# A change to a kernel

A Trainium2 kernel in Tile for eight cores. Each change is traced through the code before it is run; then its result is given, and at the end why.

## The inputs

From the reference program:

~~~python
kernel_name = 'mk_seq_preln_d1_jaxref_r4_bbffd6'
~~~

The reference program's inputs, by name, type and shape, before any split over the cores:

~~~text
L0_attn_hidden_states: bfloat16 [16, 1024, 256]
L0_attn_in_proj_w: bfloat16 [1024, 256]
L0_attn_conv_w: bfloat16 [512, 1, 4]
L0_attn_conv_b: bfloat16 [512]
L0_attn_x_proj_w: bfloat16 [192, 128]
L0_attn_dt_proj_w: bfloat16 [512, 16]
L0_attn_dt_proj_b: bfloat16 [512]
L0_attn_A_log: bfloat16 [512, 16]
L0_attn_Dskip: bfloat16 [512]
L0_attn_out_proj_w: bfloat16 [256, 512]
L0_ffn_w_gate: bfloat16 [704, 256]
L0_ffn_w_up: bfloat16 [704, 256]
L0_ffn_w_down: bfloat16 [256, 704]
~~~

## The kernel

This version passes the check below. Lines that stand in the diff are not repeated here, as marked.

~~~python
import concourse.bass as bass
import concourse.tile as tile
from concourse import mybir
ACT = mybir.ActivationFunctionType
ALU = mybir.AluOpType
AX = mybir.AxisListType
F32 = mybir.dt.float32
BF = mybir.dt.bfloat16
I16 = mybir.dt.int16
I32 = mybir.dt.int32
T = 512
NT = T // 128
NJ = T // 32
NC = 4
H, N, D, DM, FI = 4, 16, 128, 256, 704
EPS = 1e-5
GROUPS = [list(range(8))]
ALL8 = ("core_a", "core_b", "hbm")
def input_shard_spec():
    return {
        "L0_attn_hidden_states": (ALL8, None, None),
        "L0_ffn_w_gate": (ALL8, None),
        "L0_ffn_w_up": (ALL8, None),
        "L0_ffn_w_down": (ALL8, None),
    }
def kernel(tc, ins, outs):
    nc = tc.nc
    V, G, S, PE = nc.vector, nc.gpsimd, nc.scalar, nc.tensor
    hs = ins["L0_attn_hidden_states"]
    out = outs[0]
    with (
        tc.sbuf_pool(name="const", bufs=1) as cp,
        tc.sbuf_pool(name="wload", bufs=1) as wl,
        tc.sbuf_pool(name="big", bufs=2) as big,
        tc.sbuf_pool(name="work", bufs=2) as wk,
        tc.sbuf_pool(name="ssm", bufs=2) as sp,
        tc.psum_pool(name="pmm", bufs=4) as pmm,
        tc.psum_pool(name="pb", bufs=3) as pb,
# ... lines 39 to 44 stand in the diff
            return pmm.tile([128, 1024], BF, name="mm", tag="mm")
        def copy(dst, src):
# ... lines 47 to 57 stand in the diff
        nc.scalar.dma_start(out=cw[:], in_=ins["L0_attn_conv_w"][:, :, :].rearrange("(h p) o k -> p h (o k)", p=128))
        xw = cp.tile([96, 2, 128], BF, name="xw")
        nc.scalar.dma_start(out=xw[:], in_=ins["L0_attn_x_proj_w"][:, :].rearrange("(a p) k -> p a k", p=96))
        dtw = cp.tile([128, H, 16], BF, name="dtw")
        nc.scalar.dma_start(out=dtw[:], in_=ins["L0_attn_dt_proj_w"][:, :].rearrange("(h p) k -> p h k", p=128))
        alog = cp.tile([128, H, N], BF, name="alog")
        nc.scalar.dma_start(out=alog[:], in_=ins["L0_attn_A_log"][:, :].rearrange("(h p) k -> p h k", p=128))
        cb = cp.tile([128, H], BF, name="cb")
        dtb = cp.tile([128, H], BF, name="dtb")
        dsk = cp.tile([128, H], BF, name="dsk")
        with nc.allow_non_contiguous_dma(reason="small per-channel vectors"):
            nc.scalar.dma_start(out=cb[:], in_=ins["L0_attn_conv_b"][:].rearrange("(h p) -> p h", p=128))
# ... lines 70 to 77 stand in the diff
        wdn = wl.tile([128, 176], BF, name="wdn")
        nc.sync.dma_start(out=wdn[:], in_=ins["L0_ffn_w_down"][:, :].rearrange("m (s f) -> (m s) f", s=4))
        ident = cp.tile([128, 128], BF, name="ident")
        G.memset(ident[:], 0.0)
        G.affine_select(out=ident[:], in_=ident[:], compare_op=ALU.not_equal, fill=1.0,
                        base=0, pattern=[[-1, 128]], channel_multiplier=1)
        neghalf = cp.tile([128, 8], F32, name="neghalf")
        G.memset(neghalf[:], -0.5)
        m32 = cp.tile([128, 32], BF, name="m32")
        G.memset(m32[:], 0.0)
        for g in range(4):
            G.affine_select(out=m32[:], in_=m32[:], compare_op=ALU.not_equal, fill=1.0,
# ... lines 90 to 105 stand in the diff
            V.tensor_scalar(mm.bitcast(I32), vv.bitcast(I32), 0x7F800000, None, ALU.bitwise_and)
# ... lines 107 to 138 stand in the diff
        xwt = cp.tile([128, 192], BF, name="xwt")
        dtwt = cp.tile([16, H, 128], BF, name="dtwt")
        wot = cp.tile([128, H, 2, 128], BF, name="wot")
        dd = cp.tile([128, H, 128], BF, name="dd")
        def transposes(srcs, parts, dst):
            p = srcs[0].shape[0]
            ps = bank_bf()
            for i, s in enumerate(srcs):
# ... lines 147 to 153 stand in the diff
                       wct[:, h].rearrange("p a b c -> p (a b c)"))
        def layernorm(src, dst):
            st = wk.tile([128, NT, 6], F32, name="lnst")
            mv = wk.tile([128, NT, 2], F32, name="lnmv")
# ... lines 158 to 291 stand in the diff
                    for h in range(H):
# ... lines 293 to 338 stand in the diff
                    for kb in range(2):
# ... lines 340 to 389 stand in the diff
~~~

## The check

Each version is built for the chip and then run in the instruction-level simulator with its race detector on. The run must end, and the outputs must be finite and agree with the reference within bounds. A version can fail by a data race, a semaphore race, a deadlock, NaN or inf, wrong values, a read of memory that it has not written, or a refusal by the build. The simulator fills memory that was never written with NaN and refuses most reads of bytes that still belong to an earlier tile. Tile gives a tile its slot at its first write; tiles of one tag take their slots in the order in which the code first writes them, while other ready work may be reordered; a deadlock over slots is found when the kernel is built.

## Change 1, to the kernel above

~~~diff
--- before.py
+++ after.py
@@ -39,6 +39,13 @@
         tc.psum_pool(name="py", bufs=1) as py,
         tc.tile_pool(name="dram", bufs=2, space=bass.MemoryType.DRAM) as dp,
     ):
+        live = [0]
+        def take(k):
+            while live[0] + k > 4:
+                yield
+            live[0] += k
+        def give(k):
+            live[0] -= k
         def bank_f32(shape):
             return pmm.tile(shape, F32, name="mmf", tag="mm")
         def bank_bf():
@@ -47,11 +54,11 @@
             S.activation(dst, src, ACT.Copy)
         def load_x(c):
             b, q = divmod(c, 2)
-            x = big.tile([128, NT, DM], BF, name="x", tag="x", bufs=2)
+            x = big.tile([128, NT, DM], BF, name="x", tag="x", bufs=3)
             nc.sync.dma_start(out=x[:], in_=hs[b, q * T:(q + 1) * T, :].rearrange("(a p) k -> p a k", p=128))
             return x
         x0 = load_x(0)
-        win = cp.tile([128, 8, DM], BF, name="win")
+        win = sp.tile([128, 8, DM], BF, name="win", tag="s4", bufs=3)
         wsrc = ins["L0_attn_in_proj_w"][:, :].rearrange("(a p) k -> p a k", p=128)
         nc.sync.dma_start(out=win[:, 0:4], in_=wsrc[:, 0:4])
         cw = cp.tile([128, H, 4], BF, name="cw")
@@ -70,8 +77,8 @@
             nc.scalar.dma_start(out=dtb[:], in_=ins["L0_attn_dt_proj_b"][:].rearrange("(h p) -> p h", p=128))
             nc.scalar.dma_start(out=dsk[:], in_=ins["L0_attn_Dskip"][:].rearrange("(h p) -> p h", p=128))
         nc.sync.dma_start(out=win[:, 4:8], in_=wsrc[:, 4:8])
-        wo = cp.tile([128, 2, 512], BF, name="wo")
-        nc.sync.dma_start(out=wo[:], in_=ins["L0_attn_out_proj_w"][:, :].rearrange("(a p) k -> p a k", p=128))
+        wo = sp.tile([128, 2, 1024], BF, name="wo", tag="cc", bufs=2)
+        nc.sync.dma_start(out=wo[:, :, 0:512], in_=ins["L0_attn_out_proj_w"][:, :].rearrange("(a p) k -> p a k", p=128))
         wgu = wl.tile([88, 2, DM], BF, name="wgu")
         nc.sync.dma_start(out=wgu[:, 0, :], in_=ins["L0_ffn_w_gate"][:, :])
         nc.sync.dma_start(out=wgu[:, 1, :], in_=ins["L0_ffn_w_up"][:, :])
@@ -90,16 +97,16 @@
                             base=-32 * g, pattern=[[-1, 32]], channel_multiplier=1)
         mask = cp.tile([128, 32, N], BF, name="mask")
         G.tensor_copy(mask[:], m32[:].unsqueeze(2).to_broadcast([128, 32, N]))
-        def quant_w(dst, src, nb, p):
+        def quant_w(dst, src, nb, p, half):
             x3 = src.rearrange("p (b i) -> p b i", i=16)
-            sc = wl.tile([128, 32], F32, name="qsc")
-            inv = wl.tile([128, 32], F32, name="qinv")
+            sc = wl.tile([128, 16], F32, name="qsc")
+            inv = wl.tile([128, 16], F32, name="qinv")
             V.tensor_reduce(sc[0:p, 0:nb], x3, AX.X, ALU.max, apply_absolute_value=True)
             V.tensor_scalar(sc[0:p, 0:nb], sc[0:p, 0:nb], 1.0 / 6.0, 1e-12, ALU.mult, ALU.max)
             V.reciprocal(inv[0:p, 0:nb], sc[0:p, 0:nb])
             V.tensor_scalar(inv[0:p, 0:nb], inv[0:p, 0:nb], 1.0 - 2.0 ** -22, None, ALU.mult)
-            v = wl.tile([128, 512], F32, name="qv")
-            m = wl.tile([128, 512], F32, name="qm")
+            v = wl.tile([128, 256], F32, name="qv")
+            m = wl.tile([128, 256], F32, name="qm")
             vv, mm = v[0:p, 0:nb * 16], m[0:p, 0:nb * 16]
             v3 = vv.rearrange("p (b i) -> p b i", i=16)
             V.tensor_tensor(v3, x3, inv[0:p, 0:nb].unsqueeze(2).to_broadcast([p, nb, 16]), ALU.mult)
@@ -107,32 +114,44 @@
             V.tensor_scalar(mm, mm, 1.0, 6291456.0, ALU.max, ALU.mult)
             V.tensor_tensor(vv, vv, mm, ALU.add)
             V.tensor_tensor(vv, vv, mm, ALU.subtract)
+            if half:
+                V.tensor_scalar(sc[0:p, 0:nb], sc[0:p, 0:nb], 0.5, None, ALU.mult)
             V.tensor_tensor(dst.rearrange("p (b i) -> p b i", i=16), v3,
                             sc[0:p, 0:nb].unsqueeze(2).to_broadcast([p, nb, 16]), ALU.mult)
         def quant_a(dst, src, nb, last):
             x3 = src.rearrange("p (b i) -> p b i", i=16)
             x4 = src.rearrange("p (b r j) -> p b r j", r=8, j=2)
-            sc = wk.tile([128, 64], F32, name="asc")
-            inv = wk.tile([128, 64], F32, name="ainv")
-            sc2 = wk.tile([128, 64, 2], BF, name="asc2")
-            inv2 = wk.tile([128, 64, 2], BF, name="ainv2")
+            sc = wk.tile([128, 64], F32, name="asc", bufs=3)
+            inv = wk.tile([128, 64], F32, name="ainv", bufs=3)
+            sc2 = wk.tile([128, 64, 2], BF, name="asc2", bufs=3)
+            inv2 = wk.tile([128, 64, 2], BF, name="ainv2", bufs=3)
             V.tensor_reduce(sc[:, 0:nb], x3, AX.X, ALU.max, apply_absolute_value=True)
+            yield
             V.tensor_scalar(sc[:, 0:nb], sc[:, 0:nb], 1.0 / 6.0, 1e-12, ALU.mult, ALU.max)
+            yield
             V.reciprocal(inv[:, 0:nb], sc[:, 0:nb])
+            copy(sc2[:, 0:nb, :], sc[:, 0:nb].unsqueeze(2).to_broadcast([128, nb, 2]))
+            yield
             V.tensor_copy(inv2[:, 0:nb, :], inv[:, 0:nb].unsqueeze(2).to_broadcast([128, nb, 2]))
-            copy(sc2[:, 0:nb, :], sc[:, 0:nb].unsqueeze(2).to_broadcast([128, nb, 2]))
-            v = wk.tile([128, 1024], BF, name="av")
-            m = wk.tile([128, 1024], BF, name="am")
+            yield
+            v = wk.tile([128, 1024], BF, name="av", bufs=2)
+            m = wk.tile([128, 1024], BF, name="am", bufs=2)
             vv, mm = v[:, 0:nb * 16], m[:, 0:nb * 16]
             v4 = vv.rearrange("p (b r j) -> p b r j", r=8, j=2)
             V.tensor_tensor(v4, x4, inv2[:, 0:nb, :].unsqueeze(2).to_broadcast([128, nb, 8, 2]), ALU.mult)
+            yield
             V.tensor_scalar(mm.bitcast(I16), vv.bitcast(I16), 0x7F80, None, ALU.bitwise_and)
+            yield
             V.tensor_scalar(mm, mm, 1.0, 96.0, ALU.max, ALU.mult)
+            yield
             V.tensor_tensor(vv, vv, mm, ALU.add)
+            yield
             V.tensor_tensor(vv, vv, mm, ALU.subtract)
+            yield
             E = V if last else G
             E.tensor_tensor(dst.rearrange("p (b r j) -> p b r j", r=8, j=2), v4,
                             sc2[:, 0:nb, :].unsqueeze(2).to_broadcast([128, nb, 8, 2]), ALU.mult)
+            yield
         aneg = cp.tile([128, H * N], F32, name="aneg")
         wct = cp.tile([128, H, 4, 2, 128], BF, name="wct")
         wzt = cp.tile([128, H, 2, 128], BF, name="wzt")
@@ -147,7 +166,7 @@
                 PE.transpose(ps[0:parts, i * p:(i + 1) * p], s, ident[0:p, 0:p])
             copy(dst, ps[0:parts, 0:len(srcs) * p])
         def prep_conv(h):
-            ws = wl.tile([128, 4, DM], BF, name="ws", bufs=2)
+            ws = sp.tile([128, 8, DM], BF, name="ws", tag="sc", bufs=2)
             for k in range(4):
                 V.tensor_scalar(ws[:, k, :], win[:, h, :], cw[:, h, k:k + 1], None, ALU.mult)
             transposes([ws[:, k, kb * 128:(kb + 1) * 128] for k in range(4) for kb in range(2)], 128,
@@ -158,134 +177,227 @@
             rs = wk.tile([128, NT], F32, name="lnrs")
             for i in range(NT):
                 V.bn_stats(st[:, i, :], src(i))
-                V.bn_aggr(mv[:, i, :], st[:, i, :])
+                if i:
+                    V.bn_aggr(mv[:, i - 1, :], st[:, i - 1, :])
+                if i % 2:
+                    yield
+            V.bn_aggr(mv[:, NT - 1, :], st[:, NT - 1, :])
+            yield
             V.tensor_scalar(rs[:], mv[:, :, 1], EPS, None, ALU.add)
+            yield
             G.tensor_tensor(rs[:], rs[:], neghalf[:, 0:NT], ALU.pow)
+            yield
+            yield
+            yield
             for i in range(NT):
                 V.tensor_scalar(dst(i), src(i), mv[:, i, 0:1], rs[:, i:i + 1], ALU.subtract, ALU.mult)
+                if i % 2:
+                    yield
         xnt_of = {}
-        def front_ln(c, x):
-            xn = wk.tile([128, NT, DM], BF, name="xn")
-            layernorm(lambda i: x[:, i, :], lambda i: xn[:, i, :])
+        fr = {}
+        def g_front(c):
+            first = c == 0
+            x = x0 if first else load_x(c)
+            xn = wk.tile([128, NT, DM], BF, name="xn", bufs=1)
+            yield from layernorm(lambda i: x[:, i, :], lambda i: xn[:, i, :])
+            if first:
+                prep_conv(0)
             xnt = big.tile([128, 2, 3 + T], BF, name="xnt", tag="xnt", bufs=2)
             if c % 2 == 0:
                 G.memset(xnt[:, :, 0:3], 0.0)
             else:
                 G.tensor_copy(xnt[:, :, 0:3], xnt_of[c - 1][:, :, T:T + 3])
+            yield from take(1)
             ps = bank_bf()
             for kb in range(2):
                 for i in range(NT):
                     PE.transpose(ps[:, (kb * NT + i) * 128:(kb * NT + i + 1) * 128], xn[:, i, kb * 128:(kb + 1) * 128], ident[:])
+            yield
             copy(xnt[:, :, 3:3 + T], ps[:].rearrange("p (a b) -> p a b", a=2))
+            give(1)
             xnt_of[c] = xnt
-            return xnt
-        def front(c, x, xnt):
-            xhs, zss, ccs, deltas = [], [], [], []
+            yield
+            xhs, zss, ccs, deltas, dus = [], [], [], [], []
             for h in range(H):
-                if c == 0:
+                if first and h:
                     prep_conv(h)
-                xh = big.tile([128, T], BF, name="xh", tag="xh", bufs=6)
-                xhs.append(xh)
+                if h % 2 == 0:
+                    yield from take(2)
                 ps = bank_f32([128, 512])
                 for k in range(4):
                     for kb in range(2):
                         PE.matmul(ps[:], wct[:, h, k, kb, :], xnt[:, kb, k:k + 512],
                                   start=(k == 0 and kb == 0), stop=(k == 3 and kb == 1))
-                S.activation(xh[:], ps[:], ACT.Silu, bias=cb[:, h:h + 1])
-            if c == 0:
+                    if k == 1:
+                        yield
+                xh = big.tile([128, T], BF, name="xh", tag="xh", bufs=8)
+                xhs.append((xh, ps))
+                yield
+                if h % 2:
+                    for hh in (h - 1, h):
+                        S.activation(xhs[hh][0][:], xhs[hh][1][:], ACT.Silu, bias=cb[:, hh:hh + 1])
+                    give(2)
+                    yield
+            xhs = [a for a, _ in xhs]
+            if first:
                 transposes([win[:, 4 + h, kb * 128:(kb + 1) * 128] for h in range(H) for kb in range(2)], 128,
                            wzt[:].rearrange("p a b c -> p (a b c)"))
                 transposes([xw[:, a, :] for a in range(2)], 128, xwt[:])
                 transposes([dtw[:, h, :] for h in range(H)], 16, dtwt[:].rearrange("p a b -> p (a b)"))
+                transposes([wo[:, a, hh * 128:(hh + 1) * 128] for hh in range(H) for a in range(2)], 128,
+                           wot[:].rearrange("p a b c -> p (a b c)"))
+            pss = []
             for h in range(H):
-                zs = big.tile([128, T], BF, name="zs", tag="zs", bufs=6)
-                zss.append(zs)
+                if h % 2 == 0:
+                    yield from take(2)
                 ps = bank_f32([128, 512])
                 for kb in range(2):
                     PE.matmul(ps[:], wzt[:, h, kb, :], xnt[:, kb, 3:515], start=(kb == 0), stop=(kb == 1))
-                S.activation(zs[:], ps[:], ACT.Silu)
-            bt = big.tile([128, NJ * N], BF, name="bt", tag="bt", bufs=2)
+                pss.append(ps)
+                if h % 2:
+                    yield
+                    for hh in (h - 1, h):
+                        zs = big.tile([128, T], BF, name="zs", tag="zs", bufs=8)
+                        zss.append(zs)
+                        S.activation(zs[:], pss[hh][:], ACT.Silu)
+                    give(2)
+                    yield
+            bt = big.tile([128, NJ * N], BF, name="bt", tag="bt", bufs=1)
+            yield from take(1)
             ps = bank_f32([128, 512])
             for h in range(H):
                 for j in range(NJ):
                     PE.matmul(ps[32 * h:32 * h + 32, j * N:(j + 1) * N], xhs[h][:, 32 * j:32 * j + 32],
                               xwt[:, h * 48 + 16:h * 48 + 32], start=True, stop=True)
+                if h % 2:
+                    yield
             copy(bt[:], ps[:, 0:NJ * N])
-            bds = []
+            give(1)
+            yield
+            bds = [big.tile([128, 4, 32, N], BF, name="bd", tag="bd", bufs=8) for _ in range(4)]
+            def blockdiag(j2):
+                E = V if first else G
+                E.tensor_tensor(bds[j2 // 2][:, (j2 % 2) * 2:(j2 % 2) * 2 + 2],
+                                mask[:].unsqueeze(1).to_broadcast([128, 2, 32, N]),
+                                bt[:].rearrange("p (j n) -> p j n", n=N)[:, 2 * j2:2 * j2 + 2].unsqueeze(2).to_broadcast([128, 2, 32, N]),
+                                ALU.mult)
+            for hp in range(0, H, 2):
+                dtrs, pts = [], []
+                for h in (hp, hp + 1):
+                    yield from take(2)
+                    pd = bank_f32([128, 512])
+                    PE.matmul(pd[0:16, :], xwt[:, h * 48:h * 48 + 16], xhs[h][:], start=True, stop=True)
+                    pc = bank_f32([128, 512])
+                    PE.matmul(pc[0:16, :], xwt[:, h * 48 + 32:h * 48 + 48], xhs[h][:], start=True, stop=True)
+                    yield
+                    dtr = wk.tile([16, T], BF, name="dtr", bufs=2)
+                    copy(dtr[:], pd[0:16, :])
+                    cr = wk.tile([16, T], BF, name="cr", bufs=2)
+                    copy(cr[:], pc[0:16, :])
+                    give(2)
+                    c_d = dp.tile([16, T], BF, name="c_d", bufs=8)
+                    nc.sync.dma_start(out=c_d[:, :], in_=cr[:])
+                    ccs.append(c_d)
+                    dtrs.append(dtr)
+                    blockdiag(h * 2)
+                    yield
+                yield from take(2)
+                for h, dtr in zip((hp, hp + 1), dtrs):
+                    pt = bank_f32([128, 512])
+                    PE.matmul(pt[:], dtwt[:, h, :], dtr[:], start=True, stop=True)
+                    pts.append(pt)
+                blockdiag(hp * 2 + 1)
+                yield
+                for h, pt in zip((hp, hp + 1), pts):
+                    delta = big.tile([128, T], BF, name="delta", tag="delta", bufs=8)
+                    S.activation(delta[:], pt[:], ACT.Softplus, bias=dtb[:, h:h + 1])
+                    deltas.append(delta)
+                give(2)
+                yield
+                for h in (hp, hp + 1):
+                    du = wk.tile([128, T], BF, name="du", bufs=4)
+                    E = V if first else G
+                    E.tensor_tensor(du[:], deltas[h][:], xhs[h][:], ALU.mult)
+                    dus.append(du)
+                blockdiag(hp * 2 + 3)
+                yield
+            dut = big.tile([128, NJ, 128], BF, name="dut", tag="dut", bufs=2)
             for half in range(2):
-                js = slice(half * 8, half * 8 + 8)
-                bd = big.tile([128, 8, 32, N], BF, name="bd", tag="bd", bufs=3)
-                bds.append(bd)
-                E = V if c == 0 else G
-                E.tensor_tensor(bd[:],
-                                mask[:].unsqueeze(1).to_broadcast([128, 8, 32, N]),
-                                bt[:].rearrange("p (j n) -> p j n", n=N)[:, js].unsqueeze(2).to_broadcast([128, 8, 32, N]),
-                                ALU.mult)
-            dut = big.tile([128, NJ, 128], BF, name="dut", tag="dut", bufs=2)
-            dus = []
-            for h in range(H):
-                pd = bank_f32([128, 512])
-                PE.matmul(pd[0:16, :], xwt[:, h * 48:h * 48 + 16], xhs[h][:], start=True, stop=True)
-                dtr = wk.tile([16, T], BF, name="dtr", bufs=2)
-                copy(dtr[:], pd[0:16, :])
-                pc = bank_f32([128, 512])
-                PE.matmul(pc[0:16, :], xwt[:, h * 48 + 32:h * 48 + 48], xhs[h][:], start=True, stop=True)
-                cr = wk.tile([16, T], BF, name="cr")
-                copy(cr[:], pc[0:16, :])
-                c_d = dp.tile([16, T], BF, name="c_d", bufs=8)
-                nc.sync.dma_start(out=c_d[:, :], in_=cr[:])
-                ccs.append(c_d)
-                pt = bank_f32([128, 512])
-                PE.matmul(pt[:], dtwt[:, h, :], dtr[:], start=True, stop=True)
-                delta = big.tile([128, T], F32, name="delta", tag="delta", bufs=6)
-                S.activation(delta[:], pt[:], ACT.Softplus, bias=dtb[:, h:h + 1])
-                deltas.append(delta)
-                du = wk.tile([128, T], BF, name="du", bufs=4)
-                E = V if c == 0 else G
-                E.tensor_tensor(du[:], delta[:], xhs[h][:], ALU.mult)
-                dus.append(du)
-            for half in range(2):
+                yield from take(1)
                 ps = bank_bf()
                 for h in range(H):
                     for jj in range(8):
                         j = half * 8 + jj
                         PE.transpose(ps[32 * h:32 * h + 32, jj * 128:(jj + 1) * 128], dus[h][:, 32 * j:32 * j + 32], ident[:])
+                    if h % 2:
+                        yield
                 copy(dut[:, half * 8:half * 8 + 8, :].rearrange("p a b -> p (a b)"), ps[:])
-            return dict(x=x, xh=xhs, zs=zss, cc=ccs, delta=deltas, bd=bds, dut=dut, yz=[])
+                give(1)
+                yield
+            fr[c] = dict(x=x, xh=xhs, zs=zss, cc=ccs, delta=deltas, bd=bds, dut=dut, yz=[])
         carry = [cp.tile([128, H * N], BF, name=f"carry{b}") for b in range(2)]
         NG = 4
-        def scan_head(c, f, h):
+        NTILE = NC * H * N
+        LAE, LAF, LAC, LAY = 4, 2, 1, 2
+        da_of, bp_of, cc_of, s4_of, sc_of, y_of = {}, {}, {}, {}, {}, {}
+        def where(i):
+            c, r = divmod(i, H * N)
+            h, n = divmod(r, N)
+            return c, h, n
+        def emit_cc(slot):
+            c, h, n = where(slot * NG)
+            cc = sp.tile([128, NG, T], BF, name="cc", tag="cc", bufs=2)
+            nc.sync.dma_start(out=cc[:], in_=fr[c]["cc"][h][n:n + NG, :].unsqueeze(0).to_broadcast([128, NG, T]))
+            cc_of[slot] = cc
+        def emit_exp(i):
+            c, h, n = where(i)
+            da = sp.tile([128, T], F32, name="da", bufs=LAE + 2)
+            S.activation(da[:], fr[c]["delta"][h][:], ACT.Exp, scale=aneg[:, h * N + n:h * N + n + 1])
+            da_of[i] = da
+        def emit_fill(i):
+            c, h, n = where(i)
+            bd, dut = fr[c]["bd"], fr[c]["dut"]
+            bp = pb.tile([128, T], F32, name="bp")
+            for j in range(NJ):
+                PE.matmul(bp[:, 32 * j:32 * j + 32], dut[32 * h:32 * h + 32, j, :], bd[j // 4][32 * h:32 * h + 32, j % 4, :, n],
+                          start=True, stop=True)
+            bp_of[i] = bp
+        def emit_scan(i):
+            c, h, n = where(i)
             b, q = divmod(c, 2)
-            y = py.tile([128, T], F32, name="y")
-            bd, dut = f["bd"], f["dut"]
-            for g in range(N // NG):
-                cc = sp.tile([128, NG, T], BF, name="cc", bufs=2)
-                nc.sync.dma_start(out=cc[:], in_=f["cc"][h][g * NG:(g + 1) * NG, :].unsqueeze(0).to_broadcast([128, NG, T]))
-                s4 = sp.tile([128, NG, T], BF, name="s4", bufs=2)
-                for k in range(NG):
-                    n = g * NG + k
-                    hn = h * N + n
-                    da = sp.tile([128, T], F32, name="da", bufs=4)
-                    S.activation(da[:], f["delta"][h][:], ACT.Exp, scale=aneg[:, hn:hn + 1])
-                    bp = pb.tile([128, T], F32, name="bp")
-                    for j in range(NJ):
-                        PE.matmul(bp[:, 32 * j:32 * j + 32], dut[32 * h:32 * h + 32, j, :], bd[j // 8][32 * h:32 * h + 32, j % 8, :, n],
-                                  start=True, stop=True)
-                    V.tensor_tensor_scan(s4[:, k, :], da[:], bp[:], 0.0 if q == 0 else carry[b][:, hn:hn + 1], ALU.mult, ALU.add)
-                if q == 0:
-                    copy(carry[b][:, h * N + g * NG:h * N + (g + 1) * NG], s4[:, :, T - 1])
-                sc = sp.tile([128, NG, T], BF, name="sc", bufs=2)
-                G.tensor_tensor(sc[:], s4[:], cc[:], ALU.mult)
-                for k in range(NG):
-                    PE.matmul(y[:], ident[:], sc[:, k, :], start=(g == 0 and k == 0), stop=False)
-            PE.matmul(y[:], dd[:, h, :], f["xh"][h][:], start=False, stop=True)
-            yz = big.tile([128, T], BF, name="yz", tag="yz", bufs=6)
-            V.tensor_tensor(yz[:], y[:], f["zs"][h][:], ALU.mult)
-            f["yz"].append(yz)
-        def back(c, f):
+            slot, k = divmod(i, NG)
+            if k == 0:
+                s4_of[slot] = sp.tile([128, NG, T], BF, name="s4", tag="s4", bufs=3)
+            s4 = s4_of[slot]
+            hn = h * N + n
+            V.tensor_tensor_scan(s4[:, k, :], da_of.pop(i)[:], bp_of.pop(i)[:], 0.0 if q == 0 else carry[b][:, hn:hn + 1], ALU.mult, ALU.add)
+        def emit_prod(slot):
+            c, h, n = where(slot * NG)
+            b, q = divmod(c, 2)
+            s4 = s4_of.pop(slot)
+            if q == 0:
+                copy(carry[b][:, h * N + n:h * N + n + NG], s4[:, :, T - 1])
+            sc = sp.tile([128, NG, T], BF, name="sc", tag="sc", bufs=2)
+            G.tensor_tensor(sc[:], s4[:], cc_of.pop(slot)[:], ALU.mult)
+            sc_of[slot] = sc
+        def emit_y(slot, k):
+            c, h, n = where(slot * NG + k)
+            if n == 0:
+                y_of[c, h] = py.tile([128, T], F32, name="y")
+            y = y_of[c, h]
+            PE.matmul(y[:], ident[:], sc_of[slot][:, k, :], start=(n == 0), stop=False)
+            if n == N - 1:
+                PE.matmul(y[:], dd[:, h, :], fr[c]["xh"][h][:], start=False, stop=True)
+        def emit_yz(c, h):
+            yz = big.tile([128, T], BF, name="yz", tag="yz", bufs=5)
+            V.tensor_tensor(yz[:], y_of.pop((c, h))[:], fr[c]["zs"][h][:], ALU.mult)
+            fr[c]["yz"].append(yz)
+        def g_back(c):
+            f = fr[c]
             last = c == NC - 1
-            x2 = big.tile([128, NT, DM], F32, name="x2", tag="x2", bufs=2)
+            x2 = big.tile([128, NT, DM], F32, name="x2", tag="x2", bufs=1)
             for i2 in range(NT // 2):
+                yield from take(1)
                 ps = bank_f32([128, 2, DM])
                 for a in range(2):
                     i = 2 * i2 + a
@@ -293,46 +405,66 @@
                         PE.matmul(ps[:, a, :], f["yz"][h][:, i * 128:(i + 1) * 128], wot[:, h].rearrange("p a b -> p (a b)"),
                                   start=(h == 0), stop=False)
                     PE.matmul(ps[:, a, :], ident[:], f["x"][:, i, :], start=False, stop=True)
+                yield
                 copy(x2[:, 2 * i2:2 * i2 + 2, :], ps[:])
-            xn2 = wk.tile([128, NT, DM], BF, name="xn2", bufs=1)
-            layernorm(lambda i: x2[:, i, :], lambda i: xn2[:, i, :])
-            xq = wk.tile([128, NT, DM], BF, name="xq", bufs=1)
-            quant_a(xq[:].rearrange("p a k -> p (a k)"), xn2[:].rearrange("p a k -> p (a k)"), 64, last)
+                give(1)
+            yield
+            xn2 = wk.tile([128, NT, DM], BF, name="xn2", tag="xnq", bufs=2)
+            yield from layernorm(lambda i: x2[:, i, :], lambda i: xn2[:, i, :])
+            xq = wk.tile([128, NT, DM], BF, name="xq", tag="xnq", bufs=2)
+            yield from quant_a(xq[:].rearrange("p a k -> p (a k)"), xn2[:].rearrange("p a k -> p (a k)"), 64, last)
+            yield from take(1)
             ps = bank_bf()
             for kb in range(2):
                 for i in range(NT):
                     PE.transpose(ps[:, (kb * NT + i) * 128:(kb * NT + i + 1) * 128], xq[:, i, kb * 128:(kb + 1) * 128], ident[:])
-            xqt = big.tile([128, 2, T], BF, name="xqt", tag="xqt", bufs=2)
+            yield
+            xqt = big.tile([128, 2, T], BF, name="xqt", tag="xqt", bufs=1)
             copy(xqt[:].rearrange("p a b -> p (a b)"), ps[:])
+            give(1)
             f["x2"], f["xqt"] = x2, xqt
+            yield
         wall = cp.tile([128, 8, 608], BF, name="wall")
-        def ffn_weights():
+        def g_weights():
             mine = wl.tile([128, 608], BF, name="mine")
-            V.memset(mine[:], 0.0)
+            G.memset(mine[:], 0.0)
             wq = wl.tile([88, 2, DM], BF, name="wq")
-            quant_w(wq[:].rearrange("p a k -> p (a k)"), wgu[:].rearrange("p a k -> p (a k)"), 32, 88)
+            for a in range(2):
+                quant_w(wq[:, a, :], wgu[:, a, :], 16, 88, a == 0)
+                yield
             wdq = wl.tile([128, 176], BF, name="wdq")
-            quant_w(wdq[:], wdn[:], 11, 128)
+            quant_w(wdq[:], wdn[:], 11, 128, False)
+            yield
+            yield from take(1)
             ps = bank_bf()
             for a in range(2):
                 for kb in range(2):
                     o = (a * 2 + kb) * 88
                     PE.transpose(ps[:, o:o + 88], wq[:, a, kb * 128:(kb + 1) * 128], ident[0:88, 0:88])
+            yield
             copy(mine[:, 0:352], ps[:, 0:352])
+            give(1)
+            yield from take(1)
             ps = bank_bf()
             for fb in range(2):
                 PE.transpose(ps[0:88, fb * 128:(fb + 1) * 128], wdq[:, fb * 88:(fb + 1) * 88], ident[:])
+            yield
             copy(mine[0:88, 352:608].rearrange("p (s f m) -> p f s m", s=4, f=2),
                  ps[0:88, 0:256].rearrange("p (f m s) -> p f s m", f=2, s=4))
+            give(1)
+            yield
+            yield
             with tc.collective(replica_groups=GROUPS, shared_outs=[wall[:]], sems=1) as cc:
                 (recv,) = cc.sems
                 inc = cc.remote_dma_broadcast_einops(wall[:], mine[:], remote_sem=recv, repeat="R p f -> S p R f")
                 cc.wait_inc(recv, inc, acquire=[wall[:]])
-        def ffn_tile(c, f, i):
+            yield
+        def g_ffn(c, i):
+            f = fr[c]
             last = c == NC - 1
             b, q = divmod(c, 2)
-            hh = wk.tile([128, 2, 352], BF, name="hh")
-            for half in range(2):
+            hh = wk.tile([128, 2, 352], BF, name="hh", bufs=2)
+            def mm(half):
                 gp = bank_f32([128, 4, 88])
                 up = bank_f32([128, 4, 88])
                 for a, ps in ((0, gp), (1, up)):
@@ -340,50 +472,127 @@
                         o = (a * 2 + kb) * 88
                         PE.matmul(ps[:], f["xqt"][:, kb, i * 128:(i + 1) * 128], wall[:, half * 4:half * 4 + 4, o:o + 88],
                                   start=(kb == 0), stop=(kb == 1))
-                hg = wk.tile([128, 352], BF, name="hg")
-                S.activation(hg[:], gp[:].rearrange("p a b -> p (a b)"), ACT.Silu)
-                V.tensor_tensor(hh[:, half, :], hg[:], up[:].rearrange("p a b -> p (a b)"), ALU.mult)
-            hq = wk.tile([128, FI], BF, name="hq")
-            quant_a(hq[:], hh[:].rearrange("p a b -> p (a b)"), 44, last)
+                return gp, up
+            for half in range(2):
+                yield from take(2)
+                gp, up = mm(half)
+                yield
+                th = wk.tile([128, 352], F32, name="th", bufs=2)
+                ub = wk.tile([128, 352], BF, name="ub", bufs=2)
+                S.activation(th[:], gp[:].rearrange("p a b -> p (a b)"), ACT.Tanh)
+                copy(ub[:], up[:].rearrange("p a b -> p (a b)"))
+                yield
+                sg = wk.tile([128, 352], BF, name="sg", bufs=2)
+                V.scalar_tensor_tensor(sg[:], th[:], 1.0, gp[:].rearrange("p a b -> p (a b)"), ALU.add, ALU.mult)
+                give(2)
+                yield
+                V.tensor_tensor(hh[:, half, :], sg[:], ub[:], ALU.mult)
+            yield
+            hq = wk.tile([128, FI], BF, name="hq", bufs=2)
+            yield from quant_a(hq[:], hh[:].rearrange("p a b -> p (a b)"), 44, last)
+            if not last:
+                yield
+            yield from take(1)
             ps = bank_bf()
             for k in range(8):
                 PE.transpose(ps[0:88, k * 128:(k + 1) * 128], hq[:, k * 88:(k + 1) * 88], ident[:])
-            hqt = wk.tile([88, 8, 128], BF, name="hqt")
+            yield
+            hqt = wk.tile([88, 8, 128], BF, name="hqt", bufs=2)
             copy(hqt[:].rearrange("p a b -> p (a b)"), ps[0:88, :])
+            give(1)
+            yield
+            yield from take(1)
             ps = bank_f32([128, 8, 32])
             for k in range(8):
                 PE.matmul(ps[:], hqt[:, k, :], wall[0:88, :, 352 + k * 32:352 + (k + 1) * 32], start=(k == 0), stop=(k == 7))
-            if i % 2 == 0:
-                f["o"] = big.tile([128, 2, DM], BF, name="o", tag="o", bufs=2)
-            o = f["o"]
-            V.tensor_tensor(o[:, i % 2, :], ps[:].rearrange("p a b -> p (a b)"), f["x2"][:, i, :], ALU.add)
-            if i % 2 == 1:
-                every = big.tile([128, 8, 2 * DM], BF, name="every", tag="every", bufs=1)
-                with tc.collective(replica_groups=GROUPS, shared_outs=[every[:]], sems=1) as cc:
-                    (recv,) = cc.sems
-                    inc = cc.remote_dma_broadcast_einops(every[:], o[:].rearrange("p a k -> p (a k)"), remote_sem=recv, repeat="R p f -> S p R f")
-                    cc.wait_inc(recv, inc, acquire=[every[:]])
-                dst = out[:, :, :].rearrange("(r b) (q a p) k -> b q a p r k", b=2, q=2, p=128)[b, q]
-                for a in range(2):
-                    nc.sync.dma_start(out=dst[i - 1 + a], in_=every[:].rearrange("p r (a k) -> p r a k", a=2)[:, :, a, :])
-        xnt = front_ln(0, x0)
-        fr = {0: front(0, x0, xnt)}
-        S.activation(aneg[:], alog[:].rearrange("p h n -> p (h n)"), ACT.Exp)
-        V.tensor_scalar(aneg[:], aneg[:], -1.0, None, ALU.mult)
-        for h in range(H):
-            V.tensor_scalar(dd[:, h, :], ident[:], dsk[:, h:h + 1], None, ALU.mult)
-        for c in range(NC):
+            yield
+            o = big.tile([128, DM], BF, name="o", tag="o", bufs=2)
+            V.tensor_tensor(o[:], ps[:].rearrange("p a b -> p (a b)"), f["x2"][:, i, :], ALU.add)
+            give(1)
+            yield
+            yield
+            every = big.tile([128, 8, DM], BF, name="every", tag="every", bufs=2)
+            with tc.collective(replica_groups=GROUPS, shared_outs=[every[:]], sems=1) as cc:
+                (recv,) = cc.sems
+                inc = cc.remote_dma_broadcast_einops(every[:], o[:], remote_sem=recv, repeat="R p f -> S p R f")
+                cc.wait_inc(recv, inc, acquire=[every[:]])
+            dst = out[:, :, :].rearrange("(r b) (q a p) k -> b q a p r k", b=2, q=2, p=128)[b, q]
+            nc.sync.dma_start(out=dst[i], in_=every[:])
+            yield
+        def run(*gens):
+            gens = list(gens)
+            while gens:
+                for g in list(gens):
+                    if next(g, "end") == "end":
+                        gens.remove(g)
+        ET = mybir.EngineType
+        with tc.manual_schedule(engines={ET.PE, ET.Activation, ET.DVE, ET.Pool}):
+            run(g_front(0))
+            S.activation(aneg[:], alog[:].rearrange("p h n -> p (h n)"), ACT.Exp)
+            V.tensor_scalar(aneg[:], aneg[:], -1.0, None, ALU.mult)
             for h in range(H):
-                scan_head(c, fr[c], h)
-                if c == 0 and h == 0:
-                    ffn_weights()
-                    transposes([wo[:, a, hh * 128:(hh + 1) * 128] for hh in range(H) for a in range(2)], 128,
-                               wot[:].rearrange("p a b c -> p (a b c)"))
-                if c > 0:
-                    ffn_tile(c - 1, fr[c - 1], h)
-                if h == 1 and c + 1 < NC:
-                    xx = load_x(c + 1)
-                    fr[c + 1] = front(c + 1, xx, front_ln(c + 1, xx))
-            back(c, fr[c])
-        for i in range(NT):
-            ffn_tile(NC - 1, fr[NC - 1], i)
+                V.tensor_scalar(dd[:, h, :], ident[:], dsk[:, h:h + 1], None, ALU.mult)
+            for s_ in range(LAC):
+                emit_cc(s_)
+            for i in range(LAE):
+                emit_exp(i)
+            for i in range(LAF):
+                emit_fill(i)
+            PER = H * N
+            active, ffn_wait, later = [("w", g_weights())], [], []
+            front = None
+            def side(reps):
+                if ffn_wait and sum(1 for t, _ in active if t == "f") < 2:
+                    active.append(("f", g_ffn(*ffn_wait.pop(0))))
+                blocked = bool(ffn_wait) or any(t == "f" for t, _ in active)
+                for a in list(active):
+                    if a[0] == "b" and blocked:
+                        continue
+                    for _ in range(2 if a[0] == "b" else reps):
+                        if a in active and next(a[1], "end") == "end":
+                            active.remove(a)
+            for i in range(NTILE + LAY * NG + 1):
+                c, pos = divmod(i, PER)
+                if pos == 0 and c + 1 < NC:
+                    front = g_front(c + 1)
+                while pos >= PER - LAE - 4 and front is not None:
+                    if next(front, "end") == "end":
+                        front = None
+                    else:
+                        side(1)
+                if i < NTILE:
+                    if i % NG == 0 and i // NG + LAC < NTILE // NG:
+                        emit_cc(i // NG + LAC)
+                    if i + LAE < NTILE:
+                        emit_exp(i + LAE)
+                    if i + LAF < NTILE:
+                        emit_fill(i + LAF)
+                    emit_scan(i)
+                for fn in later:
+                    fn()
+                later = []
+                ys, yk = divmod(i - LAY * NG, NG)
+                if 0 <= ys < NTILE // NG:
+                    emit_y(ys, yk)
+                    yc, yh, yn = where(ys * NG + yk)
+                    if yn == N - 1:
+                        def fin(yc=yc, yh=yh):
+                            emit_yz(yc, yh)
+                            if yh == H - 1:
+                                def seq(yc=yc):
+                                    yield
+                                    yield from g_back(yc)
+                                    ffn_wait.extend((yc, t) for t in range(NT))
+                                active.append(("b", seq()))
+                        later.append(fin)
+                if i < NTILE and i % NG == NG - 1:
+                    emit_prod(i // NG)
+                if front is not None and pos >= 4:
+                    if next(front, "end") == "end":
+                        front = None
+                side(1 + i % 2)
+            while active or ffn_wait or later:
+                for fn in later:
+                    fn()
+                later = []
+                side(1)
~~~

### Trace

1. Hunks in order.
   - `take`/`give`: a trace-time counter of `mm` banks, limit 4.
   - Tag `x` goes to 3 slots; `win` moves into tag `s4`, `wo` into `cc`, `ws` into `sc`.
   - `quant_w` works on 256 columns with a `half` flag; `quant_a` and `layernorm` become generators.
   - `g_front`: `xh`, `zs`, `delta` get 8 slots (`delta` now BF), `bt` 1, `bd` 8 quarter tiles.
   - The scan is split into `emit_*` functions; `yz` has 5 slots, `x2` and `xqt` 1.
   - `g_weights` and `g_ffn` use tanh in place of Silu; `every` is 2 slots of [128, 8, DM].
   - The driver runs under `manual_schedule` for four engines.

2. Bank accounting. Does any generator hold banks while it waits in `take`? In `g_front`, `g_back`, `g_weights` and `g_ffn` each `take` is followed by its own `give` before the next `take`, so no hold-and-wait exists. Each `give` stands after the last emitted read; for example `give(2)` in `g_ffn` follows `V.scalar_tensor_tensor(sg...)`, the second reader of `gp`, and the copy of `up`. `prep_conv(1)` takes an uncounted bank while `ps` of h=0 is live: ps0, prep, ps1 make 3 of 4, with no other generator running. PSUM is 4+3+1 = 8 banks.

3. Shared tags at start. Each of `win`, `ws` and `wo` is 4096 bytes, as are `s4`, `sc` and `cc`. The last reads of `win` and `wo` are transposes in `g_front(0)`, before the first `emit_cc`. `wo` is written in 0:512 and read only to `hh*128+128` = 512. `ws` is written for k 0..3 and read for the same.

4. Scan slots in program order. `da`: trip i emits exp i+4 before scan i, so 5 live of 6. `bp`: i, i+1, i+2 are 3 of 3. `cc`: slot s+1 is allocated at trip 4s, and slot s-1 ended at `emit_prod` on trip 4s-1, so 2 of 2. `sc`: slot s is made at 4s+3 and last read by `emit_y` at 4s+11; `emit_prod(s+2)` is on that same trip, but after `emit_y`, so 2 of 2. `s4` ends with its own prod.

5. `y` has one slot. Head 0 ends with n=15 at i=23, `fin` goes into `later`, and at i=24 `for fn in later` runs `emit_yz` before `emit_y` of the next head. At the end, `emit_y` of 255 is i=263, and `range` reaches 264, where the last `fin` runs and appends `g_back(3)`. The order closes.

6. Front pacing. Yields: layernorm 2+1+1+3+2 = 9, transpose 2, conv 10, z 4, bt 3, dt 14, dut 6, total 48. Starting at pos 4, it ends near pos 52, and the `while` flushes it from pos 56, before `emit_exp` reaches the next chunk at pos 60, `emit_cc` at 60 and `emit_fill` at 62. A front stalled in `take` during the flush still runs `side(1)`, so bank holders advance.

7. Back and FFN pacing. `g_back(0)` starts about pos 9 of chunk 1 with some 25 yields at two per trip, so it ends near pos 22. One `g_ffn` has 24 yields at 1.5 per trip, about 16 trips; four, two at a time, end near pos 56 apart from stalls. Does `yz` run out? `yz` (c+1, 0) at pos 24 uses the fifth slot; (c+1, 1) at pos 40 needs `g_back(c)`'s first matmuls to be emitted, and those come near pos 10 to 14. A spill of `g_ffn` past pos 64 has more than 30 trips of margin. `x(c+2)` is loaded at chunk c+1 pos 0 and needs only x(c-1), whose reader `g_back(c-1)` ran early in chunk c. With 3 slots that is free.

8. Other reuse. `xh(c)` ends at `dd` matmul, pos 7 of the next chunk; the rewrite by the next front comes after pos 15. `zs(c)` ends at pos 8, rewritten after 25. `delta`, `bd` and `dut` of chunk c are read up to its end, and chunk c+2's are written later. `bt`'s eight `blockdiag` calls precede the next front. `x2` and `xqt` are single, but `blocked` keeps `g_back(c+1)` from starting until every `g_ffn(c)` is done. Temporaries in `quant_a` have at most two users, since back is blocked during FFN. `lnst` has one front and one back user on 2 slots.

9. Indices. `blockdiag` gets j2 = 0,2,1,3,4,6,5,7: all eight. Element j=2*j2 lies in tile j2//2 at (j2%2)*2, which equals j//4 and j%4 in `emit_fill`. Tiles are first written in order 0,1,2,3.

10. Gate arithmetic. `half` scales `sc` by 0.5 after v was quantised, only for a==0, the gate. So gp = g/2, and (tanh(g/2)+1)*g/2 = silu(g). Halving is exact. `quant_w` needs at most 16 blocks and 256 columns; `wdn` has 11 and 176. `delta` in BF adds about 2^-9 relative error to the exponent, and `ub` one rounding; both resemble roundings already in the path, though the bounds are not shown.

11. Operand rules. `scalar_tensor_tensor` reads `th` from SBUF and `gp` from PSUM; the scan reads `da` from SBUF and `bp` from PSUM. The Trainium skill's PSUM page allows VectorE one PSUM tensor input, which both keep. GpSimd operands (among them `bt`, `mask`, `delta`, `xh`, `s4`, `cc`, `mine`) are all in SBUF. In `g_back`, the group for a=1 starts after that for a=0 stops; clearing bits leaves a=0's data. Interleaved groups lie in separate banks.

12. SBUF, bytes per partition.
   - const: 2272 (small items, `ident`, `mask`) + 256 + 8192 + 2048 + 384 + 1024 + 2048 + 1024 + 256 + 9728 = 27232.
   - wload: 1024+352+64+64+1024+1024+1216+1024+352 = 6144.
   - big: 6144+4160+8192+8192+512+32768+8192+8192+5120+4096+2048+1024+8192 = 96832.
   - work: 320+3072+8192+2048+2048+2048+4096+4096+2816+2816+1408+1408+2816+4096 = 41280.
   - ssm: 12288+8192+8192+12288 = 40960.
   - Total 212448. The Trainium skill's SBUF page gives about 208 KiB usable, so only a few hundred bytes remain. It fits narrowly.

13. Collectives. `mine` is fully set by `G.memset` before its partial copies, and `wall` is acquired before `g_ffn` begins, since `g_weights` has about ten yields in chunk 0. `every` has 2 slots for up to two FFN streams, each collective opened and closed between yields in the same order on all cores. How the builder places the ready signals under `manual_schedule` is not printed.

14. Weighing. No certain fault was found. The riskiest reuse is `sc` with 2 slots, closed by `emit_y` standing before `emit_prod`, and `yz` with 5, closed by the pacing of `g_back`. Residual risks are the narrow SBUF margin, a slot deadlock in the collectives, and BF `delta` accuracy. The forecast is a pass.

Verdict before the run: it passes the check (chance of passing: 77 in 100).

### Result

The version passed the check.

## Why change 1 passed

A near version deadlocked:

~~~text
concourse.bass_interp.DeadlockException: Deadlock detected!
Tile x2_4736 (needed by I-4771, InstActivation from kernel.py::47) is waiting for a slot of tag 'x2' (without tag= or offset=, a tile's tag is its name) of pool 'big' (bufs=1); all of that tag's slots are held by x2_2685.
Tile bp_4886 (needed by I-4887, InstMatmult from kernel.py::339) is waiting for a slot of tag 'bp' (without tag= or offset=, a tile's tag is its name) of pool 'pb' (bufs=3); all of that tag's slots are held by bp_4785, bp_4816, bp_4849.
[cut]
~~~

From that version to this one (the hunks that bear on the fault; 24 others are left out):

~~~diff
--- before.py
+++ after.py
@@ -375,4 +398,5 @@
             x2 = big.tile([128, NT, DM], F32, name="x2", tag="x2", bufs=1)
             for i2 in range(NT // 2):
+                yield from take(1)
                 ps = bank_f32([128, 2, DM])
                 for a in range(2):
@@ -384,4 +408,5 @@
                 yield
                 copy(x2[:, 2 * i2:2 * i2 + 2, :], ps[:])
+                give(1)
             yield
             xn2 = wk.tile([128, NT, DM], BF, name="xn2", tag="xnq", bufs=2)
@@ -506,11 +542,23 @@
             active, ffn_wait, later = [("w", g_weights())], [], []
             front = None
+            def side(reps):
+                if ffn_wait and sum(1 for t, _ in active if t == "f") < 2:
+                    active.append(("f", g_ffn(*ffn_wait.pop(0))))
+                blocked = bool(ffn_wait) or any(t == "f" for t, _ in active)
+                for a in list(active):
+                    if a[0] == "b" and blocked:
+                        continue
+                    for _ in range(2 if a[0] == "b" else reps):
+                        if a in active and next(a[1], "end") == "end":
+                            active.remove(a)
             for i in range(NTILE + LAY * NG + 1):
                 c, pos = divmod(i, PER)
                 if pos == 0 and c + 1 < NC:
                     front = g_front(c + 1)
-                if pos >= PER - LAE - 4 and front is not None:
-                    run(front)
-                    front = None
+                while pos >= PER - LAE - 4 and front is not None:
+                    if next(front, "end") == "end":
+                        front = None
+                    else:
+                        side(1)
                 if i < NTILE:
                     if i % NG == 0 and i // NG + LAC < NTILE // NG:
@@ -543,18 +591,8 @@
                     if next(front, "end") == "end":
                         front = None
-                nf = sum(1 for t, _ in active if t == "f")
-                if ffn_wait and nf < 2:
-                    active.append(("f", g_ffn(*ffn_wait.pop(0))))
-                for a in list(active):
-                    if next(a[1], "end") == "end":
-                        active.remove(a)
+                side(1 + i % 2)
             while active or ffn_wait or later:
                 for fn in later:
                     fn()
                 later = []
-                nf = sum(1 for t, _ in active if t == "f")
-                if ffn_wait and nf < 2:
-                    active.append(("f", g_ffn(*ffn_wait.pop(0))))
-                for a in list(active):
-                    if next(a[1], "end") == "end":
-                        active.remove(a)
+                side(1)
~~~

The weakest place is the single slot of `x2`. `g_back(c+1)` first writes its tile in `copy(x2[:, 2 * i2:2 * i2 + 2, :], ps[:])`, on ScalarE, while every `g_ffn(c, i)` still reads the old tile in `f["x2"][:, i, :]`. The near version advanced each generator once per trip. By count its `g_back` ran from pos 8 to about 34, and four `g_ffn`, two at a time at 25 calls each, ran to about pos 83. The next `g_back` began at pos 72.

Under `manual_schedule` the copy then stood ahead of ScalarE work that the old tile's readers needed. The message shows the wait: an InstActivation waits for `x2`, held by `x2_2685`. That the old tile's readers stand behind it follows from the code: they need `copy(hqt[:]...)` on ScalarE. The full `bp` slots are likely the consequence: VectorE work that needs ScalarE, such as `V.bn_stats` on the new `x2`, comes to stand ahead of later scans.

Here `side` skips a back while `blocked = bool(ffn_wait) or any(t == "f" for t, _ in active)` holds, and `1 + i % 2` speeds the FFN. The deciding rule comes from the message and the code: under a pinned engine order, a new tile of a one-slot tag must be emitted after the old tile's last reader where that reader needs work that stands behind the new tile's first write. `take`/`give` bound the `mm` banks in the same way. The message as cut names no `mm` tile, so that risk is not run.

On a chip. No chip run of this version is shown, and a pass in the simulator leaves that open.

The trace in hindsight. The forecast was right. Step 8 decided it: "`blocked` keeps `g_back(c+1)` from starting until every `g_ffn(c)` is done". Steps 2, 4 and 7 close banks, scan slots and `yz`.

Four counts are off. Step 13: "`g_weights` has about ten yields"; the code has eight. Step 7: back "starts about pos 9" and ends "near pos 22"; without stalls it starts at pos 8 and its 26 calls end at pos 20. Its first matmuls, put "near pos 10 to 14", are then emitted at pos 8 and 9. Step 7 also has `x(c+2)` loaded at "pos 0"; `g_front` is a generator first advanced at pos 4, so the load is emitted there. None of these changes a conclusion.

The recount confirms 48 front yields, 24 FFN yields and 212448 bytes. The pass settles the narrow SBUF margin, the accuracy with BF `delta`, and the collectives' ready signals, which step 13 left to an unseen builder.

To carry over. When interleaved generators are emitted under a manual engine order and a tag drops to one slot, check that something in the driver keeps the next writer's emission behind the last reader of the old tile, and count trips to see whether pacing alone would do it.
